# A change to a kernel

A Trainium2 kernel in Tile. Each change is traced through the code before it is run; then its result is given, and at the end why.

## The inputs

From the reference program:

~~~python
kernel_name = 'mk_xattn_ffn_d2_seqx_r4_1d46a8'
~~~

The reference program's inputs, by name, type and shape:

~~~text
x: float32 [2, 1024, 256]
ctx_1024: float32 [2, 77, 256]
fside_1x1xSxS2_0: float32 [1, 1, 1024, 77]
mask_BxSxS2_if1: int32 [2, 1024, 77]
L0_xattn_Wq: float32 [256, 256]
L0_xattn_Wk: float32 [256, 256]
L0_xattn_Wv: float32 [256, 256]
L0_xattn_Wo: float32 [256, 256]
L0_ffn_router_w: float32 [32, 256]
L0_ffn_router_bias: float32 [32]
L0_ffn_gate_w: float32 [32, 128, 256]
L0_ffn_up_w: float32 [32, 128, 256]
L0_ffn_down_w: float32 [32, 256, 128]
L0_ffn_sgate_w: float32 [512, 256]
L0_ffn_sup_w: float32 [512, 256]
L0_ffn_sdown_w: float32 [256, 512]
L1_xattn_Wq: float32 [256, 256]
L1_xattn_bq: float32 [256]
L1_xattn_Wk: float32 [256, 256]
L1_xattn_bk: float32 [256]
L1_xattn_Wv: float32 [256, 256]
L1_xattn_bv: float32 [256]
L1_xattn_Wo: float32 [256, 256]
L1_xattn_bo: float32 [256]
L1_ffn_gate_w: float32 [8, 256]
L1_ffn_gate_b: float32 [8]
L1_ffn_expert_bias: float32 [8]
L1_ffn_w1: float32 [8, 256, 1024]
L1_ffn_b1: float32 [8, 1024]
L1_ffn_w2: float32 [8, 1024, 256]
L1_ffn_b2: float32 [8, 256]
~~~

## The kernel

This version passes the check below. Parts that the changes do not touch are left out, as marked.

~~~python
from contextlib import ExitStack
import concourse.bass as bass
import concourse.bass_isa as bass_isa
import concourse.tile as tile
from concourse import mybir
from concourse.masks import make_identity
from concourse._compat import with_exitstack
F32 = mybir.dt.float32
I32 = mybir.dt.int32
BF16 = mybir.dt.bfloat16
F16 = mybir.dt.float16
AF = mybir.ActivationFunctionType
ALU = mybir.AluOpType
AX = mybir.AxisListType
PSUM = bass.MemoryType.PSUM
P = 128
D = 256
KC = D // P
B = 2
S = 1024
N = B * S
NT = N // P
# ... lines 23 to 26 left out
HG = 8
NG = H // HG
SK = 77
RW = HG * SK
NV = (RW + P - 1) // P
# ... lines 32 to 37 left out
VW = DH + 1
VSEG = [(0, 3, 0), (1, 3, 3 * VW), (3, 3, 6 * VW), (4, 3, 9 * VW), (6, 2, 12 * VW)]
VC = 14 * VW
RUNS = [(0, 4), (4, 4), (8, 4), (12, 4)]
NSD = 1
BT = 2
EPS = 1e-5
class Step:
    def __init__(self, eng, cost, need=(), acq=(), rel=(), ev=(), lat=0.0, wait=True):
        self.eng, self.cost, self.lat, self.wait = eng, cost, lat, wait
        self.need, self.acq, self.rel, self.ev = need, acq, rel, ev
def _on(eng):
# ... lines 50 to 55 stand in the diff
        self.bufs = {k: [0.0] * n for k, n in caps.items()}
        self.events, self.free, self.chains = {}, {}, []
    def add(self, prio, gen, after=0.0):
        self.chains.append([prio, gen, after, next(gen, None)])
    def start(self, c):
        st = c[3]
        t = max(c[2], self.free.get(st.eng, 0.0))
        for e in st.need:
            t = max(t, self.events.get(e, FAR))
        for b in st.acq:
            t = max(t, min(self.bufs[b], default=FAR))
        return t
    def run(self):
        while True:
# ... lines 70 to 84 stand in the diff
                self.bufs[b].remove(min(self.bufs[b]))
            c[3] = next(c[1], None)
            self.free[st.eng] = t + st.cost
            end = t + st.cost + st.lat + HOP
            for b in st.rel:
                self.bufs[b].append(end)
            for e in st.ev:
# ... lines 92 to 94 left out
def tile_xattn_ffn(ctx: ExitStack, tc: tile.TileContext, t_in, out):
    nc = tc.nc
    const = ctx.enter_context(tc.tile_pool(name="const", bufs=1))
    small = ctx.enter_context(tc.tile_pool(name="small", bufs=4))
# ... lines 99 to 103 left out
    ctxT = const.tile([P, KC, B, SK], F32, tag="ctx", name="ctx")
    def load_x(t0, t1):
        nc.sync.dma_start(x[:, t0:t1, :], t_in["x"][:, t0:t1, :])
# ... lines 107 to 123 left out
    vm = const.tile([P, B * NG, VC // VW], F32, tag="vm", name="vm")
    selv = const.tile([SK, NV, P], F16, tag="selv", name="selv")
# ... lines 126 to 134 left out
    def value_constants():
        yield POOL(0.8)
        vmask = const.tile([P, NV, HG], F32, tag="vmask", name="vmask")
        nc.gpsimd.memset(vmask, 1.0)
        nc.gpsimd.affine_select(
            out=vmask, in_=vmask, compare_op=ALU.is_ge, fill=0.0,
            base=0, pattern=[[P, NV], [-SK, HG]], channel_multiplier=1,
        )
        nc.gpsimd.affine_select(
            out=vmask, in_=vmask, compare_op=ALU.is_ge, fill=0.0,
            base=SK - 1, pattern=[[-P, NV], [SK, HG]], channel_multiplier=-1,
        )
        yield POOL(0.8)
        for j, (h0, nh, c0) in enumerate(VSEG):
            c = c0 // VW
            nc.gpsimd.tensor_copy(
                vm[:, :, c : c + nh], vmask[:, j, None, h0 : h0 + nh].to_broadcast([P, B * NG, nh])
            )
        yield DVE(0.5, ev=["selv"])
        sf = selv.rearrange("p j r -> p (j r)")
        nc.vector.memset(sf[:, RW:], 0.0)
        nc.vector.tensor_copy(
            sf[:, :RW].rearrange("p (h k) -> p h k", k=SK),
            ident[:SK, None, :SK].to_broadcast([SK, HG, SK]),
        )
    def other_constants(wk):
        def counted(dst, pattern, base, mult, nm):
            ii = wk.tile(dst.shape, I32, tag="cnt_" + nm, name=nm + "i", bufs=1)
            nc.gpsimd.iota(ii, pattern=pattern, base=base, channel_multiplier=mult)
            return dst, ii
        yield POOL(1.5)
# ... lines 166 to 173 left out
        yield POOL(0.6)
# ... lines 175 to 192 left out
    def load(shape, src, nm):
        d = const.tile(shape, F32, tag=nm, name=nm)
        nc.sync.dma_start(d, src)
        return d
    def ln_begin(t0, nt):
        d = dict(t0=t0, nt=nt)
        for nm, sh in (("st", [P, nt, 6]), ("mv", [P, nt, 2]), ("v", [P, nt]), ("r0", [P, nt]), ("q", [P, nt])):
            d[nm] = small.tile(sh, F32, tag=f"ln{nm}{nt}", name="ln" + nm)
        return d
    def ln_stats(d, i):
        nc.vector.bn_stats(d["st"][:, i, :], x[:, d["t0"] + i, :])
    def ln_aggr(d):
        for i in range(d["nt"]):
            nc.vector.bn_aggr(d["mv"][:, i, :], d["st"][:, i, :])
    def ln_var(d):
        nc.vector.tensor_scalar(d["v"], d["mv"][:, :, 1], EPS, None, ALU.add)
    def ln_root(d):
        nc.gpsimd.tensor_tensor(d["r0"], d["v"], nhalf[:, : d["nt"]], ALU.pow)
    def ln_newton(d, i, eng=None):
        r0, q, eng = d["r0"], d["q"], eng or nc.vector
        if i == 0:
            eng.tensor_tensor(q, r0, r0, ALU.mult)
        elif i == 1:
            eng.tensor_tensor(q, q, d["v"], ALU.mult)
        elif i == 2:
            eng.tensor_scalar(q, q, -0.5, 1.5, ALU.mult, ALU.add)
        else:
            eng.tensor_tensor(q, r0, q, ALU.mult)
    def ln_shift(d):
        nc.vector.scalar_tensor_tensor(d["r0"], d["mv"][:, :, 0], -1.0, d["q"], ALU.mult, ALU.mult)
    def ln_apply(d, i, dst, on_dve=False):
        if on_dve:
            nc.vector.tensor_scalar(
                dst, x[:, d["t0"] + i, :], d["mv"][:, i, 0:1], d["q"][:, i : i + 1],
# ... lines 227 to 229 left out
        nc.scalar.activation(
            dst, x[:, d["t0"] + i, :], AF.Identity,
            bias=d["r0"][:, i : i + 1], scale=d["q"][:, i : i + 1],
        )
    def rows_of(dst, t0, nt):
        return dst[t0 * P : (t0 + nt) * P, :].rearrange("(i p) d -> p i d", p=P)
    def pow2(bound, pool, nm, least):
        n = bound.shape[1]
        b = pool.tile([P, n], F32, tag=nm + "b", name=nm + "b")
        nc.vector.tensor_scalar(b, bound, least, None, ALU.max)
        e = pool.tile([P, n], I32, tag=nm + "e", name=nm + "e")
        nc.vector.tensor_scalar(e, b.bitcast(I32), 0x7F800000, None, ALU.bitwise_and)
        s = pool.tile([P, 2, n], F32, tag=nm + "s", name=nm + "s")
        nc.vector.tensor_scalar(
            s[:, 0, :].bitcast(I32), e, -1.0, float((127 + 127 + 14) << 23), ALU.mult, ALU.add
# ... lines 245 to 262 stand in the diff
        nc.sync.dma_start(v, vec.partition_broadcast(3))
        yield DVE(1.3)
        parts = []
        for i in range(3):
            p = pool.tile([3, D], BF16, tag=f"tr_p{i}", name=f"{nm}p{i}")
            nc.vector.tensor_copy(p, v)
            if i < 2:
                nc.vector.tensor_tensor(v, v, p, ALU.subtract)
            parts.append(p)
        yield POOL(0.2)
        r = o[nm] = const.tile([P, D], BF16, tag=nm, name=nm)
        nc.gpsimd.memset(r, 0.0)
        yield DVE(1.5)
        for i in range(3):
            nc.vector.scalar_tensor_tensor(
                r[:3], parts[i], rowsel[:3, i : i + 1], r[:3], ALU.mult, ALU.add
            )
    def attn_prep(l, o, ap, wk, ps, tag, w, maski=None):
        o["wq"], o["wo"] = w[:, 0], w[:, 3]
        if l == 1:
            yield DVE(0.7)
            o["mask"] = ap.tile([P, NT, SK], BF16, tag="negm", name="negm")
            nc.vector.tensor_scalar(o["mask"], maski, 0.0, -(2.0 ** 100), ALU.is_equal, ALU.mult)
        yield PE(4.0, acq=[tag])
        pk = ps.tile([P, NG, B * SK], F32, tag=tag, name="pk")
# ... lines 288 to 292 left out
                    start=(kc == 0), stop=(kc == KC - 1),
                )
        if l == 0:
            kT = pk
        else:
            yield ACT(0.7, rel=[tag])
            kT = wk.tile([P, NG, B * SK], F32, tag="kT", name="kT", bufs=1)
# ... lines 300 to 321 stand in the diff
        yield ACT(0.5, ev=["sq"])
        k16 = wk.tile([P, 2, NG, B * SK], F16, tag="k16", name="k16", bufs=1)
        nc.scalar.activation(k16[:, 0], kT, AF.Copy, scale=sk)
        yield DVE(0.4, rel=[tag] if l == 0 else [])
        nc.vector.scalar_tensor_tensor(k16[:, 1], kT, sk, k16[:, 0], ALU.mult, ALU.subtract)
        KS = ap.tile([KR, NP, 2, B * SK], F16, tag="KS", name=f"KS{l}")
        o["KS"] = KS
        for j0 in range(0, NP, 3):
            n = min(3, NP - j0)
            yield PE(0.13 * n, acq=[tag])
            pr = ps.tile([KR, 3, B * SK], F32, tag=tag, name="pr")
# ... lines 333 to 345 left out
    def attn_prep_v(l, o, ap, wk, ps, tag, w):
        yield PE(3.4, acq=[tag])
        pv = ps.tile([SK, B, D], F32, tag=tag, name="pv")
        for b in range(B):
            for kc in range(KC):
                nc.tensor.matmul(
                    pv[:, b], ctxT[:, kc, b, :], w[:, 2, kc, :], start=(kc == 0), stop=(kc == KC - 1)
                )
        yield DVE(0.6 if l == 0 else 1.2, rel=[tag] if l == 1 else [])
        if l == 0:
            v = pv
# ... lines 357 to 367 stand in the diff
        nc.scalar.activation(v16[:, 0], vf, AF.Copy, scale=sv[:SK])
        yield DVE(0.6, rel=[tag] if l == 0 else [])
        nc.vector.scalar_tensor_tensor(v16[:, 1], vf, sv[:SK], v16[:, 0], ALU.mult, ALU.subtract)
        yield POOL(1.0)
        VB = ap.tile([P, 2, B * NG, VC], F16, tag="VB", name=f"VB{l}")
        nq, nseg = B * NG, VC // VW
        vmf = vm.rearrange("p q h -> p (q h)")
# ... lines 375 to 378 left out
        for hl in range(2):
            for b in range(B):
                yield PE(0.5, acq=[tag], need=["selv"])
                pr = ps.tile([P, NG, nseg, DH], F32, tag=tag, name="pr")
                vq = v16[:, hl].rearrange("p (b g h d) -> p b g h d", b=B, g=NG, d=DH)
                for j, (h0, nh, c0) in enumerate(VSEG):
# ... lines 385 to 387 left out
                    )
                yield DVE(0.55, rel=[tag], ev=["VB"] if hl and b else [])
                c = slice(b * NG * nseg, (b + 1) * NG * nseg)
                nc.vector.tensor_tensor(
                    parts[hl][:, c, :DH], pr.rearrange("p g h d -> p (g h) d"),
                    vmf[:, c, None].to_broadcast([P, NG * nseg, DH]), ALU.mult,
                )
        yield ACT(0.6, ev=["wo"])
        nc.scalar.activation(w[:, 3], w[:, 3], AF.Copy, scale=iv)
    ATT_BUFS = dict(mm=2, sc=2, po=1, r=1, a=5, p16=3, pT=5, lnh=2, hT=2, q16=2, QS=2, oN=3, oT=3, route=2, rlnh=2)
    def attention(l, op, sli, pools, plan, add_y=None):
        work, ps_mm, ps_sc, ps_o, ps_r = pools
        qd = dram.tile([2, D, N], F16, tag=f"qd{l}", name=f"qd{l}")
        BW = BT * P
        per = BT * NG
        QS, outs = {}, {}
        p16s = [work.tile([P, 2, NV * P], F16, tag=f"p16_{i}", name="p16", bufs=1) for i in range(3)]
        for p16 in p16s:
            nc.gpsimd.memset(p16[:, :, RW:], 0.0)
        turns = [0]
        def gathers(ms):
            first = True
            for m in ms:
                for k in range(TOPK):
                    for i in range(BT):
                        t = BT * m + i
                        yield POOL(
                            1.2, need=["yd"] if first else [],
                            ev=[("gx", m)] if (k, i) == (TOPK - 1, BT - 1) else [],
                        )
                        first = False
                        nc.gpsimd.indirect_dma_start(
                            x[:, t, :], None, yd,
                            bass.IndirectOffsetOnAxis(ap=sli[:, t, k : k + 1], axis=0),
                            compute_op=ALU.add,
                        )
        def block(m):
            t0 = BT * m
            d = ln_begin(t0, BT)
            for i in range(BT):
                if l == 1 and t0 >= 4:
                    yield DVE(0.34, need=[("gx", m), ("y", t0 // 4)])
                    add_y(t0 + i)
                yield DVE(0.34, need=[("gx", m)] if l == 1 else [("xin", m)])
                ln_stats(d, i)
            yield DVE(0.35)
            ln_aggr(d)
            ln_var(d)
            yield POOL(0.65)
            ln_root(d)
            yield DVE(0.95)
            for i in range(4):
                ln_newton(d, i)
            ln_shift(d)
            yield ACT(0.99, acq=["lnh"])
            h = work.tile([P, BT, D], F32, tag="lnh", name="lnh", bufs=2)
            for i in range(BT):
                ln_apply(d, i, h[:, i, :])
            yield PE(0.43, acq=["mm"], rel=["lnh"])
            pt = ps_mm.tile([P, BT, KC, P], F32, tag="mm", name="pt")
            for i in range(BT):
                for kc in range(KC):
                    nc.tensor.transpose(pt[:, i, kc, :], h[:, i, kc * P : (kc + 1) * P], ident)
            yield ACT(0.48, acq=["hT"], rel=["mm"])
            hT = work.tile([P, BT, KC, P], F32, tag="hT", name="hT", bufs=2)
            nc.scalar.copy(hT, pt)
            yield PE(1.92, acq=["mm"], rel=["hT"])
            pq = ps_mm.tile([P, NG, BW], F32, tag="mm", name="pq")
            for g in range(NG):
                for kc in range(KC):
                    nc.tensor.matmul(
                        pq[:, g, :].rearrange("p (i c) -> p i c", i=BT),
                        op["wq"][:, kc, g * P : (g + 1) * P], hT[:, :, kc, :],
                        start=(kc == 0), stop=(kc == KC - 1 and l == 0),
                    )
                if l == 1:
                    nc.tensor.matmul(
                        pq[:, g, :], op["bq3"][:, g * P : (g + 1) * P], ones_b[:, :BW],
                        start=False, stop=True,
                    )
            yield ACT(0.57, need=["sq"], acq=["q16"])
            q16 = work.tile([P, 2, NG, BW], F16, tag="q16", name="q16", bufs=2)
            nc.scalar.activation(q16[:, 0], pq, AF.Copy, scale=op["sq"])
            yield DVE(0.66, rel=["mm"])
            nc.vector.scalar_tensor_tensor(q16[:, 1], pq, op["sq"], q16[:, 0], ALU.mult, ALU.subtract)
            c = slice(m * BW, (m + 1) * BW)
            yield SYNC(0.2, lat=2.4, rel=["q16"])
            for hl in range(2):
                nc.sync.dma_start(qd[hl, :, c].rearrange("(g p) c -> p g c", p=P), q16[:, hl])
            yield SYNC(0.2, lat=2.4, acq=["QS"], ev=[("QS", m)])
            q = QS[m] = work.tile([KR, NP, BW], F16, tag="QS", name="QS", bufs=2)
            for i, hl in enumerate((0, 0, 1)):
# ... lines 480 to 482 left out
        def unit(t, g):
            u = t * NG + g
            m = t // BT
            yield PE(
                0.51, need=["KS", ("QS", m)] + ([("sc", u - 1)] if u else []), acq=["sc"],
                ev=[("sc", u)], rel=["QS"] if u % per == per - 1 else [],
            )
            KS, q = op["KS"], QS[m]
            sc = ps_sc.tile([P, HG, P], F32, tag="sc", name="sc")
            c = slice((t % BT) * P, (t % BT + 1) * P)
            for i in range(2):
                for j in range(2):
                    pr = 4 * g + 2 * i + j
                    nc.tensor.matmul(
                        sc[:, 2 * (2 * i + j) : 2 * (2 * i + j) + 2, :SK], q[:, pr, c],
# ... lines 498 to 500 left out
                if l == 1:
                    nc.tensor.matmul(
                        sc[:, 4 * i : 4 * i + 4, :SK], ident_b,
                        op["mask"][:, t : t + 1, :].to_broadcast([P, HG // 2, SK]),
                        start=False, stop=True,
                    )
            sck = sc[:, :, :SK]
            mx = small.tile([P, HG], F32, tag="mx", name="mx", bufs=8)
            mxb = mx[:, :, None].to_broadcast([P, HG, SK])
            if l == 0:
                yield DVE(0.71, acq=["a"], rel=["sc"])
                a = work.tile([P, HG, SK], F32, tag="a", name="a", bufs=5)
                nc.vector.scalar_tensor_tensor(
                    a, sck, op["beta"], op["bias"][:, t % TPB, None, :].to_broadcast([P, HG, SK]),
# ... lines 515 to 517 left out
                nc.vector.tensor_reduce(mx, a, AX.X, ALU.max)
                yield POOL(1.31)
                nc.gpsimd.tensor_tensor(a, a, mxb, ALU.subtract)
            else:
                yield DVE(0.71)
                nc.vector.tensor_reduce(mx, sck, AX.X, ALU.max)
                yield DVE(0.71, acq=["a"], rel=["sc"])
                a = work.tile([P, HG, SK], F32, tag="a", name="a", bufs=5)
# ... lines 526 to 529 left out
            yield ACT(0.61, acq=["p16"])
            p16 = p16s[turns[0] % 3]
            turns[0] += 1
            nc.scalar.copy(p16[:, 0, :RW], af)
            yield POOL(1.31, rel=["a"])
            nc.gpsimd.tensor_tensor(p16[:, 1, :RW], af, p16[:, 0, :RW], ALU.subtract)
            yield SYNC(0.1, lat=2.6, acq=["pT"], rel=["p16"])
            pT = work.tile([P, 2 * NV, P], F16, tag="pT", name="pT", bufs=5)
            nc.sync.dma_start_transpose(pT, p16.rearrange("p a c -> p (a c)"))
            yield PE(0.37, need=["VB"], acq=["po"], rel=["pT"])
            qi = (t // TPB) * NG + g
            VB = op["VB"]
            po = ps_o.tile([P, HG, VW], F32, tag="po", name="po")
            pf = po.rearrange("p h d -> p (h d)")
            order = [(j, 0, 0) for j in (0, 2, 4, 1, 3)]
            order += [(j, a, b) for j in range(NV) for a, b in ((0, 1), (1, 0))]
            for n, (j, a, b) in enumerate(order):
                r = min(P, RW - j * P)
                h0, nh, c0 = VSEG[j]
                nc.tensor.matmul(
                    pf[:, h0 * VW : (h0 + nh) * VW], pT[:r, a * NV + j, :],
# ... lines 551 to 555 left out
            nc.vector.reciprocal(rs, po[:, :, DH])
            yield DVE(
                0.2, acq=["oN"] if g == 0 else [], need=[("o", u - 1)] if g else [],
                rel=["po"], ev=[("o", u)],
            )
            if g == 0:
                outs[t] = work.tile([P, D], F32, tag="oN", name="oN")
            nc.vector.tensor_tensor(
                outs[t][:, g * P : (g + 1) * P].rearrange("p (h d) -> p h d", d=DH),
                po[:, :, :DH], rs[:, :, None].to_broadcast([P, HG, DH]), ALU.mult,
            )
        def output(t):
            yield PE(0.22, need=[("o", t * NG + g) for g in range(NG)], acq=["mm"], rel=["oN"])
            o = outs.pop(t)
            pt = ps_mm.tile([P, KC, P], F32, tag="mm", name="pt")
            for kc in range(KC):
                nc.tensor.transpose(pt[:, kc, :], o[:, kc * P : (kc + 1) * P], ident)
            yield ACT(0.27, acq=["oT"], rel=["mm"])
            oT = work.tile([P, KC, P], F32, tag="oT", name="oT")
            nc.scalar.copy(oT, pt)
            yield PE(1.4, need=["wo"], acq=["mm"], rel=["oT"])
            pw = ps_mm.tile([P, D], F32, tag="mm", name="pw")
            for kc in range(KC):
                nc.tensor.matmul(
                    pw, oT[:, kc, :], op["wo"][:, kc, :], start=(kc == 0), stop=False
                )
            if l == 1:
                nc.tensor.matmul(pw, ones_b[:, :P], op["bo3"], start=False, stop=False)
            nc.tensor.matmul(pw, ident, x[:, t, :], start=False, stop=True)
            yield ACT(0.27, rel=["mm"], ev=[("x", t)])
            nc.scalar.copy(x[:, t, :], pw)
        ahead = 8
        if l == 1:
            plan.add(-20, gathers(range(NT // BT)))
        for m in range(NT // BT):
            plan.add(per * m - ahead, block(m))
        for t in range(NT):
            for g in range(NG):
                plan.add(t * NG + g, unit(t, g))
            plan.add(t * NG + 3, output(t))
    def rank(k, g, t0, nt, work, ps, tag):
        ne, kk, mask = k["ne"], k["kk"], k["mask"]
        mk = mask[:, t0 : t0 + nt, :]
        yield PE(0.3, acq=[tag], need=["consts"] + ([("ms", g - 1)] if g else []))
        R = ps.tile([P, nt, ne], F32, tag="mm", name="R")
        mms = [(0, ustr, mk)]
# ... lines 602 to 608 left out
        for n, (t, a, b) in enumerate(mms):
            nc.tensor.matmul(R[:, t:, :], a, b, start=(n == 0), stop=(n == len(mms) - 1))
        big = 0.17 if kk > 1 else 0.1
        yield DVE(big, ev=[("ms", g)])
        with nc.allow_low_precision(reason="integers up to 16"):
            nc.vector.tensor_reduce(
                k["msum"][:, g, :], mk.rearrange("p t e -> p e t"), AX.X, ALU.add
            )
        yield DVE(big, rel=[tag])
        Vm = k["Vm"][:, t0 : t0 + nt, :]
        nc.vector.scalar_tensor_tensor(Vm, R, 1.0, mk, ALU.add, ALU.mult)
        yield DVE(1.1 if kk > 1 else 0.15)
        m = work.tile([P, nt, 8], F32, tag=f"mr{ne}", name="mr", bufs=2)
        if kk > 1:
            V = work.tile([P, nt, ne], F32, tag=f"Vr{ne}", name="Vr", bufs=2)
            nc.vector.tensor_tensor(V, mk, ebase[:, None, :].to_broadcast([P, nt, ne]), ALU.mult)
# ... lines 625 to 627 left out
        else:
            nc.vector.tensor_reduce(m[:, :, 0:1], Vm, AX.X, ALU.add)
        yield DVE(0.5, ev=[("pf", g)])
# ... lines 631 to 636 left out
    def places(k, g, t0, nt):
# ... lines 638 to 641 left out
        yield DVE(size, need=[("pf", g), "consts"])
# ... lines 643 to 645 left out
        yield DVE(size, ev=[("oa", g)], rel=["route"])
# ... lines 647 to 652 left out
    def slots(k, ng, work, ps, tag):
        ne, kk, ns, mask = k["ne"], k["kk"], k["ns"], k["mask"]
        yield PE(0.3, acq=[tag])
        cnt = ps.tile([ne, P], F32, tag="mm", name="cnt")
# ... lines 657 to 660 left out
        yield DVE(0.7, rel=[tag])
# ... lines 662 to 666 left out
        yield PE(0.3, acq=[tag])
        po = ps.tile([P, 2, ne], F32, tag="mm", name="po")
        nc.tensor.matmul(po, cb, uu[:ne, :, :ne], start=True, stop=True)
        yield DVE(0.15, rel=[tag])
        off = work.tile([P, 2, ne], F32, tag=f"off{ne}", name="off", bufs=1)
        nc.vector.tensor_copy(off, po)
# ... lines 673 to 682 left out
        nc.vector.tensor_reduce(es_, ce, AX.X, ALU.add)
        nc.vector.tensor_tensor(Vm, V, Vm, ALU.add)
        nc.vector.tensor_scalar(es_, es_, float(ne - 1), None, ALU.min)
        yield PE(0.3, acq=[tag], ev=["pe"], wait=False)
        pe = ps.tile([1, P], F32, tag="mm", name="pe")
# ... lines 688 to 693 left out
        if kk == 1:
            nc.vector.tensor_reduce(m[:, :, 0:1], Vm, AX.X, ALU.add)
# ... lines 696 to 701 left out
        yield DVE(0.2, need=["pe"], rel=[tag], wait=False)
        nc.vector.tensor_copy(k["ei"], pe)
        parts = [
            (g, i, min(8, nt * kk)) for g, (_, nt) in enumerate(RUNS) for i in range(0, nt * kk, 8)
        ]
        for q, (g, i0, n) in enumerate(parts):
            yield DVE(ns * n * 0.00055, acq=["ob"])
            ob = k["pool"].tile([P, 2, D], F32, tag="lnh", name="ob", bufs=2)
# ... lines 710 to 717 left out
            yield PE(0.06 * n, need=[("oa", g)], acq=[] if q else [tag], rel=["ob"], wait=last)
            if q == 0:
                mp = ps.tile([P, ns], F32, tag="mm", name="mp")
# ... lines 721 to 725 left out
        yield DVE(0.4, rel=[tag])
        nc.vector.tensor_copy(k["tok"], mp)
        nc.vector.tensor_scalar(k["gi"], k["tok"], -1.0, 0.0, ALU.add, ALU.max)
    def slot_tiles(pool, ne, kk, ns):
        k = dict(ne=ne, kk=kk, ns=ns, pf={}, pool=pool)
# ... lines 731 to 737 left out
        k["oa"] = [
            pool.tile([P, P, nt * kk], F16, tag=f"oa{ne}_{g}", name="oa")
            for g, (_, nt) in enumerate(RUNS)
        ]
        return k
    def shared_weights(o, wk, wsh, wr):
        m = pers.tile([P, 2, 4], F32, tag="wsm", name="wsm")
        for i in range(3):
            yield DVE(1.1)
            nc.vector.tensor_reduce(
                m[:, 0, i : i + 1], wsh[:, i, :], AX.X, ALU.max, apply_absolute_value=True
            )
# ... lines 750 to 756 stand in the diff
        nc.vector.tensor_scalar(il, inv, 2.0 ** -11, None, ALU.mult)
        gu = pers.tile([P, 1], F32, tag="wgu", name="wgu")
        nc.vector.tensor_scalar(gu, m[:, 1, 0:1], m[:, 1, 1:2], 65536.0, ALU.mult, ALU.mult)
        sh, ih = pow2(gu, pers, "shs", 2.0 ** -60)
        o["ig"] = il[:, 0:1]
        o["cu"] = pers.tile([P, 1], F32, tag="wcu", name="wcu")
# ... lines 763 to 766 left out
        yield DVE(0.3, ev=["wr"])
# ... lines 768 to 771 left out
        nc.vector.tensor_scalar(rf[0], wr, sc[:, 3:4], None, ALU.mult)
        nc.vector.scalar_tensor_tensor(rf[1], wr, sc[:, 3:4], rf[0], ALU.mult, ALU.subtract)
        for i in range(3):
            for c in (slice(0, 512), slice(512, 1024)):
                yield ACT(0.6)
                nc.scalar.activation(wsh[:, i, c], wsh[:, i, c], AF.Copy, scale=sc[:, i : i + 1])
                yield ACT(0.5)
                nc.scalar.copy(w16[:, 0, i, c], wsh[:, i, c])
                yield POOL(1.1)
                nc.gpsimd.tensor_tensor(
                    w16[:, 1, i, c], wsh[:, i, c], w16[:, 0, i, c], ALU.subtract
                )
    HL = ((0, 0), (0, 1), (1, 0))
    def turned(h, ps):
        pt = ps.tile([P, 2, D], F32, tag="mm", name="pt")
        for a in range(2):
            for kc in range(KC):
                nc.tensor.transpose(
                    pt[:, a, kc * P : (kc + 1) * P], h[:, a, kc * P : (kc + 1) * P], ident
                )
        return pt
    def ln_steps(d):
        for i in range(d["nt"]):
            yield DVE(0.34, need=[("x", d["t0"] + i)], acq=[] if i else ["route"])
            ln_stats(d, i)
        yield DVE(0.55)
        ln_aggr(d)
        ln_var(d)
        yield POOL(0.97)
        ln_root(d)
        yield DVE(0.95)
        for i in range(4):
            ln_newton(d, i)
        ln_shift(d)
    def route0(k, t0, nt, hT, work, ps, tag, late):
        o, sc, G, m8, mask = k["sw"], k["sc"], k["G"], k["m8"], k["mask"]
        d = ln_begin(t0, nt)
        yield from ln_steps(d)
        for i in range(0, nt, 2):
            yield (DVE if late else ACT)(0.65 if late else 0.99, acq=["rlnh"])
            h = work.tile([P, 2, D], F32, tag="lnh", name="lnh", bufs=2)
            for a in range(2):
                ln_apply(d, i + a, h[:, a, :], late)
            yield SYNC(0.1, wait=False)
            nc.sync.dma_start(rows_of(hd[:, :D], t0 + i, 2), h)
            yield PE(0.43, acq=[tag], rel=["rlnh"])
            pt = turned(h, ps)
            yield ACT(0.57)
            hi = hT[:, i : i + 2, 0].rearrange("p i c n -> p i (c n)")
            nc.scalar.activation(hi, pt, AF.Copy, scale=2.0 ** 11)
            yield DVE(0.66, rel=[tag])
            nc.vector.scalar_tensor_tensor(
                hT[:, i : i + 2, 1].rearrange("p i c n -> p i (c n)"), pt, 2.0 ** 11, hi,
                ALU.mult, ALU.subtract,
            )
        yield PE(0.7, need=["wr"], acq=[tag])
        pl = ps.tile([P, nt, E0], F32, tag="mm", name="pl")
        for i in range(nt):
            for n, (a, b) in enumerate(HL):
                for kc in range(KC):
                    nc.tensor.matmul(
                        pl[:, i, :], hT[:, i, a, kc, :], o["wr"][:, b, kc, :],
# ... lines 834 to 837 left out
        yield DVE(0.6, rel=[tag])
# ... lines 839 to 843 left out
        nc.vector.tensor_reduce(m, s, AX.X, ALU.max)
# ... lines 845 to 849 left out
        nc.vector.tensor_reduce(sm, s, AX.X, ALU.add)
        nc.vector.reciprocal(sm, sm)
        p = sc[:, ts, :E0]
# ... lines 853 to 855 left out
        for i in range(nt):
            nc.vector.max(mx[:, i, :], sc[:, t0 + i, :E0])
# ... lines 858 to 860 left out
        for i in range(nt):
            nc.vector.match_replace(left[:, i, :], m8[:, t0 + i, :], sc[:, t0 + i, :], -8.0)
        nc.vector.tensor_scalar(mask[:, ts, :], left[:, :, :E0], -7.0, None, ALU.is_lt)
    def gates0(k, t0, nt):
# ... lines 865 to 867 left out
        nc.vector.tensor_reduce(sm, k["m8"][:, ts, :4], AX.X, ALU.add)
        nc.vector.tensor_scalar(sm, sm, 1e-12, None, ALU.max)
        nc.vector.reciprocal(sm, sm)
        nc.vector.tensor_tensor(
            k["G"][:, ts, :], k["sc"][:, ts, :E0], sm[:, :, None].to_broadcast([P, nt, E0]), ALU.mult
# ... lines 873 to 876 left out
    def shared_products(o, hT, i, c, dst):
        for q, (a, b) in enumerate(HL):
            for kc in range(KC):
                nc.tensor.matmul(
                    dst.rearrange("p (t n) -> p t n", t=4),
                    o["w"][:, b, i, kc * HS0 + c * P : kc * HS0 + (c + 1) * P],
                    hT[:, :, a, kc, :],
                    start=(q == 0 and kc == 0), stop=(q == 2 and kc == KC - 1),
                )
    def shared_gate(o, hT, sg, ps, tag, nm):
        for c in range(0, NHC, 2):
            yield PE(2.56, acq=[tag])
            pg = ps.tile([P, 2, 512], F32, tag=tag, name="pg")
            for a in range(2):
                shared_products(o, hT, 0, c + a, pg[:, a, :])
            yield ACT(1.0, rel=[tag], ev=[nm] if c + 2 == NHC else [])
            nc.scalar.activation(sg[:, c : c + 2, :], pg, AF.Silu, scale=o["ig"])
    def shared_rest(o, hT, sg, wk, ps, tag, bank, done, nm=None):
        w16 = o["w"]
        for c in range(NHC):
            if sg is None:
                yield PE(1.28, acq=[bank])
                pg = ps.tile([P, 512], F32, tag=tag, name="pg")
                shared_products(o, hT, 0, c, pg)
# ... lines 901 to 905 left out
            yield PE(1.28, acq=[bank] if c else [bank, "h16"], need=[nm] if nm else [])
            pu = ps.tile([P, 512], F32, tag=tag, name="pu")
            shared_products(o, hT, 1, c, pu)
# ... lines 909 to 916 left out
        for i in range(0, 4, 2):
            yield PE(2.6, acq=[bank], rel=["h16"] if i else [])
            py = ps.tile([P, 2, D], F32, tag=tag, name="py")
            for a in range(2):
                for q, (u, v) in enumerate(HL):
# ... lines 922 to 927 left out
            yield from done(i, py)
    def experts0(k, w0, es, hook):
        work = es.enter_context(tc.tile_pool(name="f0s", bufs=3))
# ... lines 931 to 933 left out
        ps_o = es.enter_context(tc.tile_pool(name="f0_o", bufs=2, space=PSUM))
        st = {}
        def take(s):
# ... lines 937 to 940 left out
            st[s] = dict(h=hs)
        def turn(s):
# ... lines 943 to 945 left out
            hT = work.tile([P, KC, P], F32, tag="hsT", name="hsT")
            nc.vector.tensor_copy(hT, pt)
            st[s]["hT"] = hT
        def up(s):
            e = regs[s]
            pu = ps_u.tile([P, 2, F0], F32, tag="pu", name="pu")
            for kc in range(KC):
                nc.tensor.matmul(
                    pu, st[s]["hT"][:, kc, :], w0[:, bass.ds(e, 1), kc * D : (kc + 1) * D],
# ... lines 955 to 967 left out
        def down(s):
            e = regs[s]
            po = ps_o.tile([P, D], F32, tag="po", name="po")
            nc.tensor.matmul(
                po, st[s]["heT"], w0[:, bass.ds(e, 1), 2 * D : 3 * D], start=True, stop=True
# ... lines 973 to 975 left out
            nc.scalar.activation(y, po, AF.Copy, scale=gate)
# ... lines 977 to 993 left out
        for s in range(NS0 + 2):
# ... lines 995 to 999 left out
                turn(s + 1)
            if s < NS0:
                up(s)
            hook(s)
            if 0 <= s - 1 < NS0:
                mid(s - 1)
            if 0 <= s - 2 < NS0:
                down(s - 2)
    def route1(k, t0, nt, work, ps, tag, late):
        d = ln_begin(t0, nt)
        yield from ln_steps(d)
        yield SYNC(0.1, wait=False)
        nc.sync.dma_start(rows_of(hx[:, D:], t0, nt), x[:, t0 : t0 + nt, :])
        hT = work.tile([P, nt, D], F32, tag="hTr", name="hTr", bufs=2)
        for i in range(0, nt, 2):
            yield (DVE if late else ACT)(0.65 if late else 0.99, acq=["rlnh"])
            h = work.tile([P, 2, D], F32, tag="lnh", name="lnh", bufs=2)
            for a in range(2):
                ln_apply(d, i + a, h[:, a, :], late)
            yield SYNC(0.1, wait=False)
            nc.sync.dma_start(rows_of(hx[:, :D], t0 + i, 2), h)
            yield PE(0.43, acq=[tag], rel=["rlnh"])
            pt = turned(h, ps)
            yield ACT(0.48, rel=[tag])
            nc.scalar.copy(hT[:, i : i + 2, :], pt)
        yield PE(0.22 * nt * KC, acq=[tag])
        pl = ps.tile([P, nt, E1], F32, tag="mm", name="pl")
        for i in range(nt):
            for kc in range(KC):
                nc.tensor.matmul(
                    pl[:, i, :], hT[:, i, kc * P : (kc + 1) * P], wr1[:, kc, :],
# ... lines 1031 to 1033 left out
        yield DVE(0.9, rel=[tag])
# ... lines 1035 to 1038 left out
        nc.vector.tensor_reduce(m, s, AX.X, ALU.max)
# ... lines 1040 to 1043 left out
        nc.vector.tensor_reduce(cm, s, AX.X, ALU.max)
# ... lines 1045 to 1047 left out
    def experts1(k, es):
        wp = es.enter_context(tc.tile_pool(name="f1w", bufs=3))
        work = es.enter_context(tc.tile_pool(name="f1s", bufs=2))
        ps_t = es.enter_context(tc.tile_pool(name="f1_t", bufs=2, space=PSUM))
        ps_h = es.enter_context(tc.tile_pool(name="f1_h", bufs=4, space=PSUM))
        ps_o = es.enter_context(tc.tile_pool(name="f1_o", bufs=2, space=PSUM))
# ... lines 1054 to 1059 left out
        def weights(s):
            w = wp.tile([P, 2 * 2048 + nf], F32, tag="w1", name="w1")
            b2 = wp.tile([P, D], F32, tag="b2", name="b2")
            nc.sync.dma_start(w, t_in["w_exp1"][:, bass.ds(ev[s], 1), :])
            nc.sync.dma_start(b2, t_in["b2"][bass.ds(ev[s], 1), :].partition_broadcast(P))
# ... lines 1065 to 1071 left out
        def turn(s):
# ... lines 1073 to 1076 left out
            hT = work.tile([P, KC, P], F32, tag="hsT", name="hsT")
            nc.vector.tensor_copy(hT, pt)
            xb = work.tile([P, D], F32, tag="xb", name="xb")
            nc.gpsimd.tensor_tensor(xb, u["h"][:, D:], u["b2"], ALU.add)
            u.update(xb=xb, hT=hT)
        def up(s):
            u = st[s]
            w, hT = u["w"], u["hT"]
            h1 = work.tile([P, nf, P], F32, tag="h1", name="h1")
            for f in range(nf):
                ph = ps_h.tile([P, P], F32, tag="ph", name="ph")
                for kc in range(KC):
                    nc.tensor.matmul(
                        ph, w[:, kc * F1 + f * P : kc * F1 + (f + 1) * P], hT[:, kc, :],
# ... lines 1091 to 1098 left out
        def down(s):
            u = st.pop(s)
            po = ps_o.tile([P, D], F32, tag="po", name="po")
            for f in range(nf):
                nc.tensor.matmul(
                    po, u["h1"][:, f, :], u["w"][:, 2048 + f * D : 2048 + (f + 1) * D],
# ... lines 1105 to 1107 left out
            nc.vector.tensor_tensor(y, po, u["xb"], ALU.add)
# ... lines 1109 to 1144 left out
    def chain(*gens):
        for g in gens:
            yield from g
# ... lines 1148 to 1151 left out
    dp = es_d.enter_context(tc.tile_pool(name="dsp", bufs=1))
    k0 = slot_tiles(dp, E0, TOPK, NS0)
    k0["sc"] = dp.tile([P, NT, E0 + 4], F32, tag="sc", name="sc")
    k0["m8"] = dp.tile([P, NT, 8], F32, tag="m8r", name="m8r")
    for i in range(4):
        nc.gpsimd.memset(k0["sc"][:, :, E0 + i : E0 + i + 1], -2.0 - i)
# ... lines 1158 to 1164 left out
    with ExitStack() as es:
# ... lines 1166 to 1168 left out
        wl = lambda q, c: q.dma_start(w[:, c], t_in["attn_w0"][:, c])
        load_x(0, BT)
        wl(nc.scalar, 1)
        nc.scalar.dma_start(ctxT, t_in["ctxT"])
        wl(nc.sync, 0)
        wl(nc.scalar, 2)
        load_x(BT, 2 * BT)
        fside = ap.tile([P, TPB, SK], F32, tag="fside", name="fside")
        nc.scalar.dma_start(fside, t_in["fside"])
        load_x(2 * BT, 4 * BT)
        wl(nc.scalar, 3)
        load_x(4 * BT, NT)
        sw = k0["sw"] = {}
        wsh = ap.tile([P, 3, 1024], F32, tag="wsh", name="wsh")
        nc.sync.dma_start(wsh, t_in["w_shared"])
        wr0 = ap.tile([P, KC * E0], F32, tag="wr0", name="wr0")
        nc.sync.dma_start(wr0, t_in["w_router"].rearrange("p c e -> p (c e)"))
        sw["rb"] = load([P, E0], t_in["router_bias"].partition_broadcast(P), "rb0")
        bq = load([P, NG], t_in["bqr"], "bq")
        bk = load([P, NG], t_in["bkr"], "bk")
        bv = load([P, D], t_in["bv"].partition_broadcast(P), "bv")
        wr1 = load([P, KC, E1], t_in["w_gate1"], "wr1")
        gb1 = load([P, E1], t_in["gate_b"].partition_broadcast(P), "gb1")
        eb1 = load([P, E1], t_in["expert_bias"].partition_broadcast(P), "eb1")
        op0 = dict(bias=fside)
        plan = Plan(ATT_BUFS)
        for m in range(NT // BT):
            plan.events["xin", m] = 3.0 + 1.5 * m
        plan.add(-30, attn_prep(0, op0, ap, ap, pools[1], "mm", w), 6.0)
        plan.add(-25, value_constants())
        plan.add(-25, attn_prep_v(0, op0, ap, ap, pools[1], "mm", w), 8.0)
# ... lines 1200 to 1206 stand in the diff
                route0(k0, t0, nt, hTs(t0, nt), dp, pools[4], "r", False),
                rank(k0, g, t0, nt, dp, pools[4], "r"), gates0(k0, t0, nt),
            ))
            plan.add(8 * g + 11, places(k0, g, t0, nt))
        plan.run()
    w0p = es_w.enter_context(tc.tile_pool(name="f0w", bufs=1, side="right"))
    w0 = w0p.tile([P, E0, 3 * D], F32, tag="w0", name="w0")
    for q in range(8):
        nc.scalar.dma_start(w0[:, 4 * q : 4 * q + 4, :], t_in["w_exp0"][:, 4 * q : 4 * q + 4, :])
    with ExitStack() as es:
        wk = es.enter_context(tc.tile_pool(name="sh", bufs=1))
        ps = es.enter_context(tc.tile_pool(name="d_mm", bufs=3, space=PSUM))
# ... lines 1219 to 1224 left out
        plan = Plan(dict(mm=3, s=4, ob=2, ssg=2, h16=1, route=1, rlnh=2))
        for t in range(NT):
            plan.events["x", t] = 0.0
        for g in range(len(RUNS) - 1):
            plan.events["oa", g] = 0.0
        plan.events["wr"] = 0.0
        g = len(RUNS) - 1
        t0, nt = RUNS[g]
        for e in ("consts", ("ms", g - 1)):
            plan.events[e] = 0.0
        plan.add(0, chain(
            route0(k0, t0, nt, hTs(t0, nt), dp, ps, "mm", True),
            rank(k0, g, t0, nt, dp, ps, "mm"), slots(k0, len(RUNS), wk, ps, "mm"),
        ))
        plan.add(1, places(k0, g, t0, nt))
        plan.add(2, gates0(k0, t0, nt), 20.0)
        plan.add(3, shared_rest(k0["sw"], hTs(0, 4), None, wk, pss, "s", "s", add_x))
        plan.run()
    es_d.close()
    with ExitStack() as es:
        ap = es.enter_context(tc.tile_pool(name="at1c", bufs=1))
        w = ap.tile([P, 4, KC, D], F32, tag="w_att", name="w_att1")
        with ExitStack() as e2:
            wk = e2.enter_context(tc.tile_pool(name="ap1", bufs=1))
            ps = e2.enter_context(tc.tile_pool(name="ap1_ps", bufs=1, space=PSUM))
            maski = wk.tile([P, NT, SK], I32, tag="maski", name="maski")
            prep = chain(
                attn_prep(1, op1, ap, wk, ps, "mm", w, maski),
                attn_prep_v(1, op1, ap, wk, ps, "mm", w),
            )
            def hook1(s):
                if s == 4:
                    nc.sync.dma_start(w, t_in["attn_w1"])
                    nc.sync.dma_start(maski, t_in["mask"])
# ... lines 1259 to 1262 left out
        dp = es_w.enter_context(tc.tile_pool(name="f1d", bufs=1, side="right"))
        k1 = slot_tiles(dp, E1, 1, NS1)
        with ExitStack() as e2:
            wk = e2.enter_context(tc.tile_pool(name="sh1", bufs=1))
# ... lines 1267 to 1278 left out
            plan = Plan(dict(ATT_BUFS, ysh=3, h16=1))
            for e in ("KS", "VB", "sq", "wo", "consts"):
                plan.events[e] = 0.0
            plan.events["yd"] = 3.0
            attention(1, op1, k0["sli"], pools, plan, add_y)
            for n in range(1, NB):
                o, hT = k0["sw"], hTs(4 * n, 4)
                plan.add(-40 + n, shared_gate(o, hT, sg[n - 1], pools[2], "sc", ("sg", n)))
                plan.add(
                    8 * n - 14,
                    shared_rest(o, hT, sg[n - 1], wk, pools[4], "mm", "r", keep_y(n), ("sg", n)),
                )
            for g, (t0, nt) in enumerate(RUNS[:-1]):
                plan.add(8 * g + 10, chain(
# ... lines 1293 to 1295 left out
            plan.run()
    with ExitStack() as e2:
        ps = e2.enter_context(tc.tile_pool(name="g_mm", bufs=4, space=PSUM))
        g = len(RUNS) - 1
        t0, nt = RUNS[g]
        plan = Plan(dict(mm=4, ob=2, route=1, rlnh=2))
        for e in ["consts", ("ms", g - 1)] + [("x", t) for t in range(NT)] + [("oa", i) for i in range(g)]:
            plan.events[e] = 0.0
        plan.add(0, chain(
            route1(k1, t0, nt, dp, ps, "mm", True), rank(k1, g, t0, nt, dp, ps, "mm"),
            slots(k1, len(RUNS), dp, ps, "mm"),
        ))
        plan.add(1, places(k1, g, t0, nt))
        plan.run()
    with ExitStack() as es:
        for _ in experts1(k1, es):
            pass
    es_w.close()
def _layout(i):
    import numpy as np
    i = {k: np.asarray(v) for k, v in i.items()}
    def rows(a):
        c = a.shape[0] // P
        return a.reshape(c, P, -1).transpose(1, 0, 2)
    a = {}
    a["x"] = rows(i["x"].reshape(N, D))
    ct = i["ctx_1024"].reshape(B * SK, D).T
    a["ctxT"] = rows(ct).reshape(P, KC, B, SK)
    for l in range(2):
        ws = [rows(i[f"L{l}_xattn_W{c}"].T) for c in "qkvo"]
        a[f"attn_w{l}"] = np.stack(ws, axis=1)
    a["fside"] = rows(i["fside_1x1xSxS2_0"].reshape(S, SK))
    a["w_shared"] = np.stack(
        [rows(i[f"L0_ffn_{c}_w"].T).reshape(P, 1024) for c in ("sgate", "sup", "sdown")], axis=1
    )
    a["w_router"] = rows(i["L0_ffn_router_w"].T)
# ... lines 1332 to 1338 left out
    a["mask"] = rows(i["mask_BxSxS2_if1"].reshape(N, SK))
# ... lines 1340 to 1342 left out
    a["bq"] = i["L1_xattn_bq"]
    a["bo"] = i["L1_xattn_bo"]
    a["w_gate1"] = rows(i["L1_ffn_gate_w"].T)
# ... lines 1346 to 1353 left out
def kernel(**inputs):
    import concourse.bacc as _bacc
    import concourse.tile as _tile
    from concourse import mybir as _mybir
    from concourse.bass_utils import run_bass_kernel_spmd as _run
    nc = _bacc.Bacc("TRN2", target_bir_lowering=False, num_devices=1)
    arrays, t_in = {}, {}
    for name, a in _layout(inputs).items():
        arrays[f"in_{name}_dram"] = a
        t_in[name] = nc.dram_tensor(
            f"in_{name}_dram", a.shape, _mybir.dt.from_np(a.dtype), kind="ExternalInput"
        ).ap()
    out = nc.dram_tensor("out_0_dram", (N, D), F32, kind="ExternalOutput").ap()
    with _tile.TileContext(nc) as tc:
        tile_xattn_ffn(tc, t_in, out)
    r = _run(nc, [arrays], core_ids=[0])
    return r.results[0]["out_0_dram"].reshape(B, S, D)
~~~

## The check

Each version is built for the chip and then run in the instruction-level simulator with its race detector on. The run must end, and the outputs must be finite and agree with the reference within bounds. A version can fail by a data race, a semaphore race, a deadlock, NaN or inf, wrong values, a read of memory that it has not written, or a refusal by the build. The simulator fills memory that was never written with NaN and refuses most reads of bytes that still belong to an earlier tile. Tile gives a tile its slot at its first write; tiles of one tag take their slots in the order in which the code first writes them, while other ready work may be reordered; a deadlock over slots is found when the kernel is built.

## Change 1, to the kernel above

~~~diff
--- before.py
+++ after.py
@@ -50,6 +50,7 @@
     return lambda cost, **k: Step(eng, cost, **k)
 PE, ACT, DVE, POOL, SYNC = (_on(e) for e in ("pe", "act", "dve", "pool", "sync"))
 HOP = 0.15
+SLACK = 0.2
 FAR = 1e9
 class Plan:
     def __init__(self, caps):
@@ -70,15 +71,18 @@
             self.chains = [c for c in self.chains if c[3] is not None]
             if not self.chains:
                 return max(self.free.values())
+            starts = [(self.start(c), c[0], n) for n, c in enumerate(self.chains)]
+            first = {}
+            for t, _, n in starts:
+                e = self.chains[n][3].eng
+                first[e] = min(t, first.get(e, FAR))
             best = {}
-            for n, c in enumerate(self.chains):
-                t = self.start(c)
-                e = c[3].eng
-                t0 = self.free.get(e, 0.0)
-                key = (t, c[0], n)
-                if e not in best or key < best[e][0]:
-                    best[e] = (key, c)
-            (t, _, _), c = min(best.values(), key=lambda b: b[0])
+            for t, prio, n in starts:
+                e = self.chains[n][3].eng
+                if t <= first[e] + SLACK:
+                    best[e] = min(best.get(e, (FAR, 0, 0.0)), (prio, n, t))
+            t, n = min((b[2], b[1]) for b in best.values())
+            c = self.chains[n]
             assert t < FAR, [(c[0], c[3].eng, c[3].need, c[3].acq) for c in self.chains]
             st = c[3]
             for b in st.acq:
@@ -245,18 +249,13 @@
         )
         nc.vector.tensor_scalar(s[:, 1, :].bitcast(I32), e, -float(14 << 23), None, ALU.add)
         return s[:, 0, :], s[:, 1, :]
-    def greatest(src, rows, pool, nm, n=1):
-        m = pool.tile([P, 2, n], F32, tag=nm + "m", name=nm + "m")
+    def greatest(src, rows, dst):
         if rows < P:
-            nc.vector.memset(m[:, 0, :], 0.0)
+            nc.vector.memset(dst, 0.0)
         nc.vector.tensor_reduce(
-            m[:rows, 0, :], src, AX.XY if len(src.shape) == 3 and n == 1 else AX.X, ALU.max,
+            dst[:rows], src, AX.XY if len(src.shape) == 3 else AX.X, ALU.max,
             apply_absolute_value=True,
         )
-        return m
-    def everywhere(m):
-        nc.gpsimd.partition_all_reduce(m[:, 1, :], m[:, 0, :], P, bass_isa.ReduceOp.absmax)
-        return m[:, 1, :]
     def three_rows(vec, pool, nm, o):
         yield SYNC(0.1, lat=3.0)
         v = pool.tile([3, D], F32, tag="tr_v", name=nm + "v")
@@ -300,22 +299,21 @@
             for g in range(NG):
                 nc.scalar.activation(kT[:, g], pk[:, g], AF.Identity, bias=bk[:, g : g + 1])
         yield DVE(1.3)
-        mq = greatest(w[:, 0], P, ap, "qb")
-        mk = greatest(kT, P, ap, "kb")
+        m = ap.tile([P, 2, 3], F32, tag="qkm", name="qkm")
+        for i, src in enumerate((w[:, 0], kT) if l == 0 else (w[:, 0], kT, bq)):
+            greatest(src, P, m[:, 0, i : i + 1])
+        yield POOL(0.5)
+        n = 2 + l
+        nc.gpsimd.partition_all_reduce(m[:, 1, :n], m[:, 0, :n], P, bass_isa.ReduceOp.absmax)
+        yield DVE(1.1)
         if l == 1:
-            mb = greatest(bq, P, ap, "bb")
-        yield POOL(1.0)
-        qb, kb = everywhere(mq), everywhere(mk)
-        if l == 1:
-            bb = everywhere(mb)
-        yield DVE(1.5)
-        qs = ap.tile([P, 1], F32, tag="qbs", name="qbs")
-        if l == 1:
-            nc.vector.scalar_tensor_tensor(qs, qb, 256.0, bb, ALU.mult, ALU.add)
+            nc.vector.scalar_tensor_tensor(
+                m[:, 1, 0:1], m[:, 1, 0:1], 256.0, m[:, 1, 2:3], ALU.mult, ALU.add
+            )
         else:
-            nc.vector.tensor_scalar(qs, qb, 256.0, None, ALU.mult)
-        sk, ik = pow2(kb, ap, "sk", 2.0 ** -15)
-        o["sq"], iq = pow2(qs, ap, "sq", 2.0 ** -15)
+            nc.vector.tensor_scalar(m[:, 1, 0:1], m[:, 1, 0:1], 256.0, None, ALU.mult)
+        to, back = pow2(m[:, 1, :2], ap, "sqk", 2.0 ** -15)
+        o["sq"], sk, iq, ik = to[:, 0:1], to[:, 1:2], back[:, 0:1], back[:, 1:2]
         beta = ap.tile([P, 1], F32, tag="beta", name="beta")
         nc.vector.tensor_scalar(beta, iq, ik, DH ** -0.5, ALU.mult, ALU.mult)
         o["beta"] = beta
@@ -357,11 +355,12 @@
         else:
             v = wk.tile([SK, B, D], F32, tag="v", name="v", bufs=1)
             nc.vector.tensor_tensor(v, pv, bv[:SK, None, :].to_broadcast([SK, B, D]), ALU.add)
-        mv = greatest(v, SK, ap, "vb")
+        m = ap.tile([P, 2], F32, tag="vm", name="vmx")
+        greatest(v, SK, m[:, 0:1])
         yield POOL(0.5)
-        vb = everywhere(mv)
+        nc.gpsimd.partition_all_reduce(m[:, 1:2], m[:, 0:1], P, bass_isa.ReduceOp.absmax)
         yield DVE(0.8)
-        sv, iv = pow2(vb, ap, "sv", 2.0 ** -60)
+        sv, iv = pow2(m[:, 1:2], ap, "sv", 2.0 ** -60)
         yield ACT(0.6)
         v16 = wk.tile([SK, 2, B * D], F16, tag="v16", name="v16", bufs=1)
         vf = v.rearrange("p b d -> p (b d)")
@@ -750,7 +749,7 @@
         yield DVE(0.15)
         nc.vector.tensor_reduce(m[:, 0, 3:4], wr, AX.X, ALU.max, apply_absolute_value=True)
         yield POOL(0.5)
-        everywhere(m)
+        nc.gpsimd.partition_all_reduce(m[:, 1, :], m[:, 0, :], P, bass_isa.ReduceOp.absmax)
         yield DVE(2.0)
         sc, inv = pow2(m[:, 1, :], pers, "wss", 2.0 ** -60)
         il = pers.tile([P, 4], F32, tag="wil", name="wil")
@@ -1200,7 +1199,7 @@
         plan.add(0, other_constants(ap))
         plan.add(4, shared_weights(sw, ap, wsh, wr0), 19.0)
         op1 = {}
-        plan.add(20, chain(three_rows(t_in["bq"], ap, "bq3", op1), three_rows(t_in["bo"], ap, "bo3", op1)))
+        plan.add(20, chain(three_rows(t_in["bq"], ap, "bq3", op1), three_rows(t_in["bo"], ap, "bo3", op1)), 30.0)
         attention(0, op0, None, pools, plan)
         for g, (t0, nt) in enumerate(RUNS[:-1]):
             plan.add(8 * g + 10, chain(
~~~

### Trace

1. The hunks, in order.
- `SLACK = 0.2`: a new constant for the planner.
- `Plan.run`: the choice of the next chain; it alters emission order on every engine, and so the turn order of `p16s` and of tagged slots.
- `greatest` now writes into a given `dst`; `everywhere` is removed.
- `attn_prep`: one tile `m` [P, 2, 3], tag "qkm" in `ap`, replaces "qbm", "kbm", "bbm", "qbs"; one all-reduce over `n = 2 + l` columns; one `pow2` of two columns, tags "sqkb", "sqke", "sqks".
- `attn_prep_v`: tile `m` [P, 2], tag "vm" in `ap`, replaces "vbm".
- `shared_weights`: the all-reduce is written inline.
- `three_rows` chain: start time 30.0 in the plan.

2. Mechanics of `run`. `start(c)` returns at most FAR. For each engine the chain at `first[e]` satisfies `t <= first[e] + SLACK`, and `(prio, n, t)` sorts below `(FAR, 0, 0.0)`, so `best[e]` is always filled. If `first[e] < FAR`, a chain at FAR fails the test. The minimum over engines is FAR only when every chain is blocked. A chain with an unmet `need` or an empty `acq` list is therefore never emitted, as before. `t0` is dropped and the printed tail does not use it.

3. Can the new order read a tile before its write is emitted? `c[3] = next(c[1], None)` runs the code behind the chosen yield, then the events are set. Most printed cross-chain reads carry needs, among them "sq" for `op["sq"]`, "KS" (later in the same chain than `beta`), "VB", "selv", "wo", ("QS", m), ("o", u), ("x", t). The read of `vm` through `vmf`: the multiplies follow `need=["selv"]`, and "selv" is set after the `vm` copies in the same chain. Lines 375 to 378, which may read `vmf` after `yield POOL(1.0)` without a need, are left out. `value_constants` starts at 0.0 with three short steps and `attn_prep_v` at 8.0 with a 3.4 matmul step first; a slack of 0.2 does not reverse that gap.

4. Slot counts. `p16s[turns[0] % 3]` is taken under `acq=["p16"]` with cap 3. Suppose units A, B, C take tiles 0, 1, 2. D needs one release and takes tile 0. Is the released one always A's? After the ACT copy come POOL(1.31) and SYNC. Under the old rule the earlier start won, which kept A ahead unless the two starts tied and B had the lower `prio`. Under the new rule B passes A on POOL when both wait for the engine, or start within 0.2, and B has the lower `prio`. That needs a lower-priority-number unit to take its p16 turn after a higher one. Score steps are chained by ("sc", u - 1), so unit u starts before u + 1, and all units have equal costs at each stage. Among tied starts the lower `prio` wins in both rules, and the slack only favours it further. Units stay in order u at each engine, so turns and releases both go in order 0, 1, 2, 0. The same argument holds for "a", "pT", "sc", "po".

5. Tag "mm" with two slots is shared by `block`, `output`, `attn_prep` and `attn_prep_v`, whose holds differ in length. At l = 0, `pk` is held to `rel=[tag]` and `pv` likewise. The plan counts free slots, and the allocator takes slots from a free pool, so a tile first written in emission order always has a slot whose release was emitted before it. The pool declarations are left out. The acq and rel pairs are not changed by the diff, so the count stays sound under another order.

6. `greatest` into slices. `w[:, 0]` is [P, KC, D], three dims, AX.XY, out [P, 1]. `kT` is [P, NG, B*SK], three dims, AX.XY; at l = 0 it is `pk` in PSUM, one PSUM input on DVE, legal. `bq` is [P, NG], two dims, AX.X. All old calls had `n == 1`, so the axis choice is the same. `dst[:rows]` of `m[:, 0, i : i + 1]` is [128, 1] at element offsets 0, 1, 2, fp32 aligned.

7. Unwritten columns of "qkm". At l = 0 columns 0 and 1 of row 0 are written; `n = 2` reads `m[:, 0, :2]` and writes `m[:, 1, :2]`. The scale reads `m[:, 1, 0:1]`, `pow2` reads `m[:, 1, :2]`. Column 2 is never read. At l = 1, `n = 3`: three columns are written, reduced, and `m[:, 1, 2:3]` is read after the all-reduce wrote it. The all-reduce operands are in SBUF, as GpSimd requires, and source and destination are disjoint.

8. In-place scale. Output and first input are the identical element `m[:, 1, 0:1]`: 256·qb (+ bb), the old `qs`. Full overlap on one element has no partial-overlap hazard. Both SBUF inputs start at partition 0. The read by `pow2` follows on DVE and Tile tracks the read-after-write on tile `m`.

9. `pow2` with `n = bound.shape[1] = 2`. `b`, `e` are [P, 2], `s` is [P, 2, 2]; `least` was 2^-15 for both old calls. Column 0 is q, column 1 is k: `o["sq"] = to[:, 0:1]`, `sk = to[:, 1:2]`, `iq = back[:, 0:1]`, `ik = back[:, 1:2]`. The mapping matches the fill order `(w[:, 0], kT, bq)`. `beta` takes `iq` as tensor and `ik` as a [P, 1] fp32 pointer. `sk` at byte offset 4 is element-aligned for ACT `scale` and the DVE scalar. Tile "sqks" lives in `ap`, which outlasts the attention, and each layer has its own `ap` ("at1c" for l = 1), so each tag is allocated once per pool.

10. Does tag "vm" collide with `vm = const.tile(..., tag="vm")`? If it shared the single slot, `m` would wait for the release of `vm`, whose readers come after `m`: a deadlock. The new tile is `ap.tile`, the old one `const.tile`. Slots belong to the pool's `bufs`, and these are different pools: `ap` is opened inside `with ExitStack() as es` (its l = 0 line is left out; at l = 1 it is "at1c"). The name is "vmx", and the Python variable is `m`, so `vmf = vm.rearrange` still reaches the constant. `m` shadows nothing used later in the printed function.

11. The V bound. `greatest(v, SK, m[:, 0:1])`: 77 < 128, so memset zeroes all 128 rows, then the reduce of [77, B, D] over XY writes rows 0 to 76. The all-reduce reads 128 written rows and writes `m[:, 1:2]`; `pow2` gets n = 1. Same values as before.

12. `shared_weights`: the inline call equals the body of `everywhere`; columns 0 to 3 of `m[:, 0, :]` are written by the three reduces and the `3:4` reduce.

13. `three_rows` at 30.0. It writes "bq3" and "bo3" in `const`, read only at l = 1, after this `plan.run()` has drained every chain. It reads `rowsel`, written in left-out lines; a later start only moves the read further behind that write. Tags "tr_v" and "tr_p" are reused in sequence within one chain. Space shrinks slightly: fewer small tiles.

14. Weighing. The merged statistics read only written columns and map to the same scales. The riskiest new access is tag "vm", closed by `ap.tile` against `const.tile`; next is the reordered emission, closed by the needs and by `("sc", u - 1)` keeping units in order. A residual chance remains that the new order exposes an unguarded read or a slot cycle in left-out lines. The forecast is a pass.

Verdict before the run: it passes the check (chance of passing: 77 in 100).

### Result

The version deadlocked.

~~~text
DeadlockException: Deadlock detected!
Tile lnmv_5733 (needed by I-6204, InstBNStatsAggregate from kernel.py::210) is waiting for a slot of tag 'lnmv2' of pool 'small' (bufs=4); all of that tag's slots are held by lnmv_5713, lnmv_5718, lnmv_5723, lnmv_5728.
Tile pu_6216 (needed by I-6217, InstMatmult from kernel.py::879) is waiting for a slot of tag 'mm' of pool 'at1_r' (bufs=1); all of that tag's slots are held by pu_6187.
If the tiles on a line above must be live at the same time, raise bufs= for their tag or give some of them another tag.
  line 1366, in kernel: with _tile.TileContext(nc) as tc:
~~~

## Trying a fix

`lnmv_5733` wants a fifth slot of `lnmv2`, for which `small` has `bufs=4`. `ln_aggr` first writes `mv` and `ln_shift` last reads it, but the `yield`s of `block` count no such slot. `gathers` has priority -20. If a step becomes ready `HOP` (0.15) after its engine frees, as likely set in a left-out line, the old earliest-start rule let a waiting `ln_root` in. `SLACK = 0.2` exceeds that gap, so the gathers hold back every root while their `gx` events admit further blocks to DVE. The fifth `bn_aggr`, I-6204, then precedes the holders' shifts. The reader of `pu_6187`, likely behind it on DVE, keeps `pu_6216` waiting. The plan must count these tiles from first statistics to last apply; shrinking `SLACK` would leave them uncounted. The printed `ln_steps` already acquires `route`.

~~~diff
--- before.py
+++ after.py
@@ -394,5 +394,5 @@
         yield ACT(0.6, ev=["wo"])
         nc.scalar.activation(w[:, 3], w[:, 3], AF.Copy, scale=iv)
-    ATT_BUFS = dict(mm=2, sc=2, po=1, r=1, a=5, p16=3, pT=5, lnh=2, hT=2, q16=2, QS=2, oN=3, oT=3, route=2, rlnh=2)
+    ATT_BUFS = dict(mm=2, sc=2, po=1, r=1, a=5, p16=3, pT=5, ln=4, lnh=2, hT=2, q16=2, QS=2, oN=3, oT=3, route=2, rlnh=2)
     def attention(l, op, sli, pools, plan, add_y=None):
         work, ps_mm, ps_sc, ps_o, ps_r = pools
@@ -428,5 +428,7 @@
                     yield DVE(0.34, need=[("gx", m), ("y", t0 // 4)])
                     add_y(t0 + i)
-                yield DVE(0.34, need=[("gx", m)] if l == 1 else [("xin", m)])
+                yield DVE(
+                    0.34, need=[("gx", m)] if l == 1 else [("xin", m)], acq=[] if i else ["ln"]
+                )
                 ln_stats(d, i)
             yield DVE(0.35)
@@ -439,5 +441,5 @@
                 ln_newton(d, i)
             ln_shift(d)
-            yield ACT(0.99, acq=["lnh"])
+            yield ACT(0.99, acq=["lnh"], rel=["ln"])
             h = work.tile([P, BT, D], F32, tag="lnh", name="lnh", bufs=2)
             for i in range(BT):
~~~

A fifth block cannot emit its first `ln_stats` until an earlier block has emitted `ln_apply`, the last reader of `q` and `r0`. All five `ln...2` tags therefore stay within four slots, and the reader of `pu_6187` is no longer behind a stuck aggregate. No memory is added. The holders need only events already met and `lnh`, which is released downstream, so the cap should close no cycle. The altered order could still expose a left-out tile that the plan does not count. Chance of passing: 80 in 100.

The patched version passed the check.

The run confirms that counting the tiles of `block` ends the deadlock at build and that the outputs pass; the patched version was not run on a chip. It cures the fault and keeps `SLACK`. It gives up the overlap of a fifth block's statistics with four blocks not yet applied. The `HOP` account and the place of the reader of `pu_6187` were guesses at left-out lines; no run tested either. I-6204 is the first `bn_aggr` of the fifth block, not the fifth `bn_aggr`, since each block issues two. A larger `bufs` for the tag, which the message also offers, was not tried and would leave the tiles uncounted.

## Why change 1 failed

A slot frees only after its tile's last use, so a plan that fixes each engine's order must not place that use, or work that it waits for, behind the write that reuses the slot on the same engine. For the `ln...2` tags of `block`, `ATT_BUFS` counted nothing. Before the change only the emission timing kept the `ln_shift` of an earlier block ahead of the fifth block's `ln_aggr`. The patched version makes the plan enforce it, whichever chain POOL prefers.

On a chip. The build stops while the instructions are being ordered, so no program exists and nothing reaches a chip.

The trace in hindsight. Step 5 went wrong: "The acq and rel pairs are not changed by the diff, so the count stays sound under another order." That holds only for tags the plan counts, and the step looked at "mm" alone. No step visited `ln_begin`: `NT // BT` gives 8 blocks on tags of `small`, and no printed pair bounded them.

Step 3 judged the slack as one shift of 0.2, and step 4 compared only units with units. Neither set `SLACK` against `HOP`, nor `plan.add(-20, gathers(...))` against `POOL(0.65)` in `block`, where the preference can repeat at every step. Step 14 ranked tag "vm" riskiest and placed any slot cycle in left-out lines, while the uncounted tags were printed. It called the reordered emission "closed by the needs and by `("sc", u - 1)` keeping units in order"; neither limits how many blocks hold a slot. Steps 7 and 10 hold, on the written columns and on tag "vm".

To carry over. When a change alters how a planner orders emission, compare every pool tag shared by concurrent chains with the planner's own caps. For each uncounted tag, check whether any order that the planner may choose, such as one where a chain of better priority holds back a step between first write and last read, lets live tiles exceed `bufs`.
